# A change to a kernel

A Trainium2 kernel in raw Bass. Each change is traced through the code before it is run; then its result is given, and at the end why.

## The inputs

From the reference program:

~~~python
kernel_name = 'mk_flamingo_gated_d1_seqx_r4_ed6da2'
~~~

The reference program's inputs, by name, type and shape:

~~~text
x: float32 [8, 512, 512]
ctx_2048: float32 [8, 1601, 512]
g_xattn: float32 [1]
g_ffn: float32 [1]
L0_xattn_wq: float32 [512, 512]
L0_xattn_bq: float32 [512]
L0_xattn_wkv: float32 [1024, 512]
L0_xattn_bkv: float32 [1024]
L0_xattn_wp: float32 [512, 512]
L0_xattn_bp: float32 [512]
L0_ffn_gate_w: float32 [32, 512]
L0_ffn_gate_bias: float32 [32]
L0_ffn_w1: float32 [32, 512, 256]
L0_ffn_w2: float32 [32, 256, 512]
L0_ffn_w3: float32 [32, 512, 256]
L0_ffn_shared_gate: float32 [512, 512]
L0_ffn_shared_up: float32 [512, 512]
L0_ffn_shared_down: float32 [512, 512]
~~~

## The kernel

This version passes the check below. Parts that the changes do not touch are left out, as marked.

~~~python
from contextlib import ExitStack
import concourse.bass as bass
from concourse import mybir
FP32, FP16, BF16, I32, U32 = (mybir.dt.float32, mybir.dt.float16, mybir.dt.bfloat16,
                              mybir.dt.int32, mybir.dt.uint32)
ALU = mybir.AluOpType
ACT = mybir.ActivationFunctionType
X_AXIS = mybir.AxisListType.X
B, N, D = 8, 512, 512
M = 1601
HEADS, DH = 16, 32
P = 128
TT = N // P
DC = D // P
KT = (M + P - 1) // P
GROUPS, GH = 4, 4
PIECES = 4
PIECE = [M // PIECES + (1 if i < M % PIECES else 0) for i in range(PIECES)]
PIECE_AT = [sum(PIECE[:i]) for i in range(PIECES)]
PAIRS = PIECES // 2
MAX_WIDE = [max(PIECE[2 * i:2 * i + 2]) for i in range(PAIRS)]
MAX_AT = [(PIECE_AT[2 * i], PIECE_AT[2 * i + 1] + PIECE[2 * i + 1] - MAX_WIDE[i]) for i in range(PAIRS)]
E, TOPK, EGROUPS, EPG, CAP, F, FS = 32, 4, 4, 8, 128, 256, 512
TOK = B * N
FSC, FC = FS // P, F // P
KSPLIT = 3 * DH
# ... lines 27 to 29 left out
CT_SLOTS = 3
SBANKS, NBANKS, HALVES = 2, 4, 3
# ... lines 32 to 38 left out
O_SCALE, O_ROUND, O_CLIP, O_INT, O_TURN, Y_AT = 3, (4, 5), (5, 6), (7, 8), 9, 10
H_STATS, H_STD, H_RSTD, H_NORM, LATE_HEADS = 0, 1, 2, (3, 4), 10
HALF_TILES = (range(TT // 2), range(TT // 2, TT))
# ... lines 42 to 47 stand in the diff
    return min(P, M - t * P)
def group(b, g):
    return b * GROUPS + g
def step_of(b, g, kt):
    return group(b, g) * KT + kt
def adds_before(s):
    return (s // KT) * len(POOL_STEPS) + POOL_STEPS.index(s % KT)
def key_tiles(b, g):
    return [("k", b, g, i) for i in range(PIECES)]
# ... lines 57 to 62 left out
def lead_tiles(b, g, kt):
    nb, ng = (b, g + 1) if g + 1 < GROUPS else (b + 1, 0)
# ... lines 65 to 67 left out
def fill_tiles(b, g, kt):
    nb, ng = (b, g + 1) if g + 1 < GROUPS else (b + 1, 0)
# ... lines 70 to 78 left out
    if g == 0 and b:
        tiles += [("v", b, t) for t in V_AT if V_AT[t] == kt]
        tiles += head_tiles(b - 1, GROUPS - 1) if kt == 2 else []
# ... lines 82 to 89 left out
    if g == GROUPS - 1 and b + 1 < B:
# ... lines 91 to 94 left out
def first_tiles():
    order = []
    for t in range(KT):
        order.append(("ctxT", 0, t))
        if values_after(t) is not None:
            order.append(("v", 0, values_after(t)))
    left = [("v", 0, t) for t in range(KT) if ("v", 0, t) not in order]
    return order + key_tiles(0, 0) + x_tiles(0) + [("q", 0, 0)] + left + max_tiles(0, 0) + [("maxT", 0, 0)]
# ... lines 103 to 115 stand in the diff
    def __init__(self):
        order = [("setup", name, c) for name in ("wqT", "wpT", "wkT", "wvT") for c in range(DC)]
        order += [("setup", "gateT"), ("setup", "swp")]
        order += first_tiles()
        for at in steps():
            order += lead_tiles(*at) + fill_tiles(*at)
        order += head_tiles(B - 1, GROUPS - 1) + [("hT", 0, c) for c in range(DC)] + [("logits", 0)]
        for f in range(B):
            order += ffn_tiles(f)
        order += [("hgT", 0)]
        for e in range(E):
            order += [("eg", e), ("eu", e)] + ([("hgT", e + 1)] if e + 1 < E else []) + [("ey", e)]
        assert len(set(order)) == len(order)
        self.banks, self.count, self.before = {}, {}, {}
        uses, held, at = [0] * NBANKS, [None] * NBANKS, 0
        for key in order:
# ... lines 132 to 142 left out
    def last_bank(self, *key):
        return self.banks[key][-1]
    def done(self, *key):
        return self.count[key]
class Steps:
    def __init__(self, engine, sem, wait_carrier=None):
        self.engine, self.sem, self.wait_carrier = engine, sem, wait_carrier
# ... lines 150 to 159 left out
def build(nc, x, ctx_in, g_xattn, g_ffn, wq, bq, wkv, bkv, wp, bp, gate_w, gate_bias, w1, w2, w3,
# ... lines 161 to 163 left out
    h_scr = nc.dram_tensor("h_rows", [TOK + CAP, D], FP32).ap()
    h_v = h_scr[0:TOK, :].rearrange("(b t p) d -> b p t d", p=P, t=TT)
    x1_scr = nc.dram_tensor("x1_rows", [TOK, D], FP32).ap()
    x1_v = x1_scr.rearrange("(b t p) d -> b p t d", p=P, t=TT)
    slot_scr = nc.dram_tensor("slot_rows", [CAP * E, 2], FP32).ap()
    slot_v = slot_scr.rearrange("(c e) w -> c e w", e=E)
# ... lines 170 to 172 left out
    ring = Ring()
    ctx = ExitStack()
    with ctx:
        def sb(name, shape, dt):
            return ctx.enter_context(nc.sbuf_tensor(name, shape, dt))
        def sem(name):
            return ctx.enter_context(nc.semaphore(name))
# ... lines 180 to 187 left out
        wqT = sb("wqT", [P, DC, D], BF16)
        wpT = sb("wpT", [P, DC, D], BF16)
        wkv_hi = sb("wkv_hi", [P, 2, DC, D], FP16)
        wkv_lo = sb("wkv_lo", [P, 2, DC, D], FP16)
# ... lines 192 to 195 left out
        swp_row = sb("swp_row", [P, D], FP32)
        bp_row = sb("bp_row", [P, D], FP32)
        bv_row = sb("bv_row", [P, D], FP32)
# ... lines 199 to 201 left out
        xin = sb("xin", [P, TT, D], FP32)
        work = sb("work", [P, TT, D], FP32)
        q_int = sb("q_int", [P, TT, D], BF16)
        qT_int = sb("qT_int", [P, DC, N], BF16)
        oT_int = sb("oT_int", [P, DC, N], BF16)
# ... lines 207 to 215 left out
        sx_row = sb("sx_row", [P, N], FP32)
        ctx_raw = sb("ctx_raw", [P, CT_SLOTS, D], FP32)
        ctx_hi_flat = sb("ctx_hi", [P, DC * M], FP16)
        ctx_hi = ctx_hi_flat[:, :].rearrange("p (c m) -> p c m", c=DC)
        ctx_lo_flat = sb("ctx_lo", [P, DC * M], FP16)
        ctx_lo = ctx_lo_flat[:, :].rearrange("p (c m) -> p c m", c=DC)
        v_sb = sb("v_sb", [P, KT, D], FP32)
        qf = sb("qf", [P, N], FP32)
        zero_rows = qf
        q_hi = sb("q_hi", [P, N], FP16)
        q_lo = sb("q_lo", [P, N], FP16)
        k_hi = sb("k_hi", [P, M], FP16)
# ... lines 228 to 234 stand in the diff
        probs = sb("probs", [P, HALVES, GH, N], FP32)
        oT_sb = sb("oT_sb", [P, N], FP32)
        sum_sb = sb("sum_sb", [P, N], FP32)
        gate_raw = sum_sb[0:E, :]
        prob_acc = sb("prob_acc", [P, GH, N], FP32)
        rsum = sb("rsum", [P, TT, GH], FP32)
# ... lines 241 to 247 stand in the diff
        picked = v_sb[:, 9, :].rearrange("p (t k e) -> p t k e", t=TT, k=TOPK)
        scores, biased, masked, cum = (v_sb[:, 10, i * TT * E:(i + 1) * TT * E].rearrange("p (t e) -> p t e", t=TT)
                                       for i in range(4))
        top8 = v_sb[:, 11, 0:TT * E].rearrange("p (t q e) -> p t q e", t=TT, q=EGROUPS)
# ... lines 252 to 259 left out
        eidxf = sb("eidxf", [P, TT, TOPK], FP32)
        chosen = sb("chosen", [P, TT, E], BF16)
        carry = sb("carry", [P, E], FP32)
        pos = sb("pos", [P, TT, TOPK], FP32)
        over = sb("over", [P, TT, TOPK], FP32)
        slotf = sb("slotf", [P, TT, TOPK], FP32)
        slot = sb("slot", [P, TT, TOPK], I32)
        wk = sb("wk", [P, TT, TOPK], FP32)
        wsum = sb("wsum", [P, TT], FP32)
        wrec = sb("wrec", [P, TT], FP32)
        payload = sb("payload", [P, TT, TOPK, 2], FP32)
        slot_init = sb("slot_init", [P, E, 2], FP32)
        payload_i = payload[:, :, :, :].bitcast(I32)
        token = sb("token", [P, TT, TOPK], FP32)
# ... lines 274 to 284 stand in the diff
        e_y = [p_sb[:, 4 + u, :] for u in range(2)]
        e_act = p_sb[:, 6, :].rearrange("p (u f n) -> p u f n", u=2, f=FC)
        e_sig, e_gsil = p_sb[:, 7, 0:FC * P], p_sb[:, 7, FC * P:2 * FC * P]
        e_slots = slot_init
# ... lines 289 to 296 left out
        shared_in = sem("shared_in")
# ... lines 298 to 300 left out
        bank_full = [sem(f"bank_full{i}") for i in range(NBANKS)]
# ... lines 302 to 336 left out
        probs_ready = sem("probs_ready")
# ... lines 338 to 340 left out
        heads_copied = sem("heads_copied")
        sums_copied = sem("sums_copied")
# ... lines 343 to 350 stand in the diff
        act_ready = sem("act_ready")
        out_ready = sem("out_ready")
        out_written = sem("out_written")
# ... lines 354 to 360 stand in the diff
        e_act_ready = sem("e_act_ready")
        e_y_ready = sem("e_y_ready")
        rows_added = [sem(f"rows_added{h}") for h in range(2)]
        block = ctx.enter_context(nc.Block())
        def full(eng, *key):
            eng.wait_ge(bank_full[ring.last_bank(*key)], ring.done(*key))
            return r_ps[ring.bank(*key)]
        def free_of(*key):
            return bank_free[ring.last_bank(*key)]
        def wait_read(eng, *key):
            eng.wait_ge(free_of(*key), ring.done(*key))
        @block.sync
        def _(sp):
            w_v = {"wq": wq.rearrange("(r p) d -> p r d", p=P), "wp": wp.rearrange("(r p) d -> p r d", p=P),
                   "wk": wkv[0:D, :].rearrange("(r p) d -> p r d", p=P),
                   "wv": wkv[D:2 * D, :].rearrange("(r p) d -> p r d", p=P)}
            sp.dma_start(probs[:, 0], w_v["wq"]).then_inc(raw_w_in[0], DMA)
            sp.dma_start(probs[:, 1], w_v["wp"]).then_inc(raw_w_in[1], DMA)
            for dst, src in ((bq_col, bq), (bk_col, bkv[0:D])):
                sp.dma_start(dst[:, :], src.rearrange("(r p) -> p r", p=P), allow_slow_non_contiguous=True).then_inc(small_in, DMA)
            for dst, src in ((bp_row, bp), (bv_row, bkv[D:2 * D]), (gbias, gate_bias)):
                sp.dma_start(dst[:, :], src.rearrange("(o n) -> o n", o=1).to_broadcast([P, src.shape[0]])
                             ).then_inc(small_in, DMA)
            for i, g_ in enumerate((g_xattn, g_ffn)):
# ... lines 385 to 388 left out
            sp.dma_start(probs[:, 0], w_v["wk"]).then_inc(raw_w_in[0], DMA)
            sp.wait_ge(w_int_ready, 2)
            sp.dma_start(probs[:, 1], w_v["wv"]).then_inc(raw_w_in[1], DMA)
# ... lines 392 to 394 left out
            sp.dma_start(slot_v, slot_init[:, :, :]).then_inc(rows_init, DMA)
            def context_in(b, t):
                last = (b, t - CT_SLOTS) if t >= CT_SLOTS else (b - 1, t - CT_SLOTS + KT - (KT % CT_SLOTS))
                if t >= CT_SLOTS:
                    key = ("ctxT", b, t - CT_SLOTS)
                    sp.wait_ge(bank_full[ring.last_bank(*key)], ring.done(*key))
                elif b:
                    key = ("ctxT", b - 1, max(u for u in range(KT) if u % CT_SLOTS == t))
                    sp.wait_ge(bank_full[ring.last_bank(*key)], ring.done(*key))
                sp.dma_start(ctx_raw[0:rows(t), t % CT_SLOTS, :], ctx_in[b, t * P:t * P + rows(t), :]
                             ).then_inc(ctx_raw_in[t % CT_SLOTS], DMA)
            def stack_queries(b, g, heads):
                sp.wait_ge(q_split, group(b, g) + 1)
                for j in heads:
                    src = slice(j * DH, (j + 1) * DH)
                    for k, part in enumerate((q_hi, q_hi, q_lo)):
                        sp.dma_start(q_stack[k * DH:(k + 1) * DH, g % 2, j, :], part[src, :]).then_inc(stack_in[j], DMA)
            def stack_keys(b, g, heads):
                wait_read(sp, "k", b, g, PIECES - 1)
                for j in heads:
                    src = slice(j * DH, (j + 1) * DH)
                    for k, part in enumerate((k_hi, k_lo, k_hi)):
                        sp.dma_start(k_stack[k * DH:(k + 1) * DH, g % 2, j, :], part[src, :]).then_inc(stack_in[j], DMA)
# ... lines 418 to 426 left out
            def maxima_turned(b, g):
                sp.wait_ge(max_row_ready, group(b, g) + 1)
                sp.dma_start(q_stack[KSPLIT:KSPLIT + 1, g % 2, :, :].rearrange("o j n -> o (j n)"),
                             max_row[:, :]).then_inc(max_in, DMA)
            def rows_out(b):
                sp.wait_ge(h_ready, (b + 1) * TT)
                sp.dma_start(h_v[b], work[:, :, :]).then_inc(h_out, DMA)
                sp.dma_start(x1_v[b], xin[:, :, :]).then_inc(x1_out, DMA)
            for t in range(KT):
                if t == 1:
                    sp.dma_start(xin[:, :, :], x_v[0]).then_inc(x_in, DMA)
# ... lines 438 to 440 left out
            for b in range(B):
                for g in range(GROUPS):
                    if g == 0 and b:
                        sp.wait_ge(x_quantised, (b + 1) * TT)
                        sp.dma_start(xin[:, :, :], x_v[b - 1]).then_inc(x_again, DMA)
                    nb, ng = (b, g + 1) if g + 1 < GROUPS else (b + 1, 0)
# ... lines 447 to 450 left out
                    if g == 1 and b + 1 < B:
                        sp.wait_ge(x_quantised, (b + 1) * TT)
                        if b:
                            sp.wait_ge(x1_out, b * DMA)
                        sp.dma_start(xin[:, :, :], x_v[b + 1]).then_inc(x_in, DMA)
                        for t in range(CT_SLOTS):
                            context_in(b + 1, t)
                    if g == 2 and b + 1 < B:
                        for t in range(CT_SLOTS, KT):
# ... lines 460 to 502 stand in the diff
        def _(pe):
            def open_tile(*key):
                for k, count in ring.before[key]:
                    pe.wait_ge(bank_free[k], count)
                return r_ps[ring.bank(*key)]
            def close(last, *key):
                last.then_inc(bank_full[ring.last_bank(*key)], 1)
            pe.wait_ge(consts_ready, 1)
            for w, name in enumerate(("wqT", "wpT")):
# ... lines 512 to 517 left out
            for w, name in enumerate(("wkT", "wvT")):
                pe.wait_ge(raw_w_in[w], 2 * DMA)
                for c in range(DC):
                    ps = open_tile("setup", name, c)
                    for r in range(4):
                        last = nc.tensor.transpose(ps[:, r * P:(r + 1) * P], probs[:, w, r, c * P:(c + 1) * P], ident[:, :])
# ... lines 524 to 539 left out
            def tile(key):
# ... lines 541 to 590 left out
                elif kind == "max":
# ... lines 592 to 596 left out
                    for ps, at in zip(r_ps[ring.bank(*key):], MAX_AT[i]):
                        last = nc.tensor.matmul(ps[:, 0:w], q_stack[0:KSPLIT, g % 2, j, qt * P:(qt + 1) * P],
                                                k_stack[0:KSPLIT, g % 2, j, at:at + w], start=True, stop=True)
# ... lines 600 to 618 left out
                elif kind == "y":
# ... lines 620 to 622 left out
                    ps = open_tile(*key)
                    for c in range(DC):
                        last = nc.tensor.matmul(ps[:, :], oT_int[:, c, t * P:(t + 1) * P], wpT[:, c, :],
# ... lines 626 to 632 stand in the diff
                elif kind == "logits":
                    for c in range(DC):
                        wait_read(pe, "hT", b, c)
                    ps = open_tile(*key)
                    for t in range(TT):
                        for c in range(DC):
                            last = nc.tensor.matmul(ps[:, t * E:(t + 1) * E], hT[:, c, t * P:(t + 1) * P], gateT[:, c, :],
                                                    start=(c == 0), stop=(c == DC - 1))
                elif kind in ("gate", "up"):
                    wt, f = (sg if kind == "gate" else su), key[2]
                    ps = open_tile(*key)
                    for c in range(DC):
                        last = nc.tensor.matmul(ps[:, :], wt[:, c, f * P:(f + 1) * P], hT[:, c, :],
                                                start=(c == 0), stop=(c == DC - 1))
                elif kind == "cum":
# ... lines 648 to 653 left out
                elif kind == "total":
# ... lines 655 to 657 left out
                elif kind == "down":
                    t = key[2]
                    pe.wait_ge(act_ready, b * FSC + FSC)
                    ps = open_tile(*key)
                    for f in range(FSC):
                        last = nc.tensor.matmul(ps[:, :], actT[:, f, t * P:(t + 1) * P], sd[:, f, :],
                                                start=(f == 0), stop=(f == FSC - 1))
                close(last, *key)
            def scores_of(s, g, j):
# ... lines 667 to 670 left out
                if s * GH + j >= SBANKS:
                    pe.wait_ge(probs_ready, s * GH + j - SBANKS + 1)
                nc.tensor.matmul(s_ps[j % SBANKS][0:w, :], k_stack[:, g % 2, j, kt * P:kt * P + w],
                                 q_stack[:, g % 2, j, :], start=True, stop=True).then_inc(scores_ready, 1)
            def heads_of(s):
# ... lines 676 to 681 left out
                pe.wait_ge(probs_ready, s * GH + GH)
# ... lines 683 to 723 left out
            last_step = step_of(B - 1, GROUPS - 1, KT - 1)
            heads_of(last_step)
            sums_of(last_step)
            accumulated_sums(B * GROUPS - 1)
            for key in head_tiles(B - 1, GROUPS - 1) + [("hT", 0, c) for c in range(DC)] + [("logits", 0)]:
                tile(key)
            pe.wait_ge(shared_in, 3 * DMA)
# ... lines 731 to 733 left out
            def rows_transposed(e):
                pe.wait_ge(e_rows_in[e % UN], (e // UN + 1) * DMA)
                ps = open_tile("hgT", e)
                for c in range(DC):
                    last = nc.tensor.transpose(ps[:, c * P:(c + 1) * P], e_rows[e % UN][:, c * P:(c + 1) * P], ident[:, :])
# ... lines 739 to 760 stand in the diff
        def _(act):
            act.wait_ge(small_in, 8 * DMA)
            act.wait_ge(rounder_ready, 1)
            nc.scalar.activation(tanhs[:, :], tanhs[:, :], ACT.Tanh).then_inc(tanh_ready, 1)
            for w, name in enumerate(("wqT", "wpT")):
                dst = (wqT, wpT)[w]
                for c in range(DC):
                    ps = full(act, "setup", name, c)[:, :].bitcast(BF16)
                    nc.scalar.copy(dst[:, c, :], ps[:, 0:D]).then_inc(free_of("setup", name, c), 1)
            for w, name in enumerate(("wkT", "wvT")):
                for c in range(DC):
                    ps = full(act, "setup", name, c)
                    nc.scalar.copy(wkv_hi[:, w, c, :], ps[:, :]).then_inc(w_hi_ready, 1)
            ps = full(act, "setup", "gateT")
            nc.scalar.copy(gateT[:, :, :].rearrange("p c e -> p (c e)"), ps[:, 0:DC * E]).then_inc(free_of("setup", "gateT"), 1)
            def deviations(ready, count, done):
                act.wait_ge(ready, count)
                nc.scalar.activation(std[:, :], mv[:, :, 1], ACT.Sqrt, bias=eps[:, :]).then_inc(done, 1)
            def normalised(dst, tiles, ready, count, done):
                act.wait_ge(ready, count)
                for t in tiles:
                    nc.scalar.activation(dst[:, t, :], xin[:, t, :], ACT.Identity, scale=rstd[:, t:t + 1],
                                         bias=shift[:, t:t + 1]).then_inc(done, 1)
            def rounded(src, tiles, ready, count, done):
                act.wait_ge(ready, count)
                for t in tiles:
                    nc.scalar.activation(src[:, t, :], src[:, t, :], ACT.Identity, scale=inv[:, t:t + 1],
                                         bias=rounder[:, 0:1]).then_inc(done, 1)
            def integers(src, tiles, ready, count, done):
                for t in tiles:
                    act.wait_ge(ready, count + t + 1)
                    nc.scalar.activation(q_int[:, t, :], src[:, t, :], ACT.Identity, bias=rounder[:, 1:2]).then_inc(done, 1)
# ... lines 793 to 808 left out
            def h_part(b, at):
                if at == H_STD:
                    deviations(h_var_ready, b + 1, h_std_ready)
                for half, tiles in enumerate(HALF_TILES):
                    if at == H_NORM[half]:
                        normalised(work, tiles, h_rstd_ready, b + 1, h_ready)
            def tile(key):
                kind, b = key[0], key[1]
                if kind == "ctxT":
                    t = key[2]
                    w = rows(t)
                    ps = full(act, *key)
                    nc.scalar.copy(ctx_hi[:, :, t * P:t * P + w],
                                   ps[:, :].rearrange("p (c m) -> p c m", c=DC)[:, :, 0:w]).then_inc(ctx_hi_ready, 1)
                elif kind == "k":
                    g, i = key[2:]
                    at, w = PIECE_AT[i], PIECE[i]
                    if i == 0 and group(b, g):
                        for j in range(GH):
                            act.wait_ge(stack_in[j], group(b, g) * 6 * DMA)
                    ps = full(act, *key)
                    nc.scalar.activation(k_hi[:, at:at + w], ps[:, 0:w], ACT.Identity,
                                         bias=bk_col[:, g:g + 1]).then_inc(k_hi_ready, 1)
                elif kind == "maxT":
                    ps = full(act, *key)
                    nc.scalar.mul(max_row[:, :], ps[0:GH * TT, 0:P], -1.0).then_inc(max_row_ready, 1)
                    act.wait_ge(max_row_ready, group(b, key[2]) + 1)
                    act.sem_inc(free_of(*key), 1)
                elif kind == "xT":
                    ps = full(act, *key)[:, :].bitcast(BF16)
                    nc.scalar.copy(qT_int[:, key[2], :], ps[:, 0:N]).then_inc(free_of(*key), 1)
                elif kind == "sx":
                    ps = full(act, *key)
                    nc.scalar.copy(sx_row[:, :], ps[:, :]).then_inc(free_of(*key), 1)
                elif kind == "oiT":
                    ps = full(act, *key)[:, :].bitcast(BF16)
                    nc.scalar.copy(oT_int[:, key[2], :], ps[:, 0:N]).then_inc(free_of(*key), 1)
                elif kind == "hT":
                    ps = full(act, *key)
                    nc.scalar.copy(hT[:, key[2], :], ps[:, :]).then_inc(free_of(*key), 1)
                elif kind == "logits":
                    if b:
                        act.wait_ge(scores_read, b)
                    ps = full(act, *key)
                    nc.scalar.activation(scores[:, :, :].rearrange("p t e -> p (t e)"), ps[:, 0:TT * E],
                                         ACT.Sigmoid).then_inc(free_of(*key), 1)
                elif kind == "gate":
                    f = b * FSC + key[2]
                    ps = full(act, *key)
                    if f:
                        act.wait_ge(act_ready, f)
                    nc.scalar.activation(sig[:, :], ps[:, :], ACT.Sigmoid).then_inc(sig_ready, 1)
            def exp_of(s, j):
# ... lines 862 to 869 left out
                nc.scalar.activation(probs[0:w, slot, j, :], s_ps[j % SBANKS][0:w, :], ACT.Exp).then_inc(probs_ready, 1)
# ... lines 871 to 916 left out
            for e in range(E):
                ps = full(act, "eg", e)
                nc.scalar.activation(e_sig[:, :], ps[:, 0:FC * P], ACT.Sigmoid).then_inc(e_sig_ready, 1)
# ... lines 920 to 922 left out
        def _(dve):
# ... lines 924 to 952 left out
            for w, scale in enumerate((swq, swp)):
# ... lines 954 to 957 left out
                quantise(probs[:, w], scale).then_inc(w_int_ready, 1)
# ... lines 959 to 979 left out
            def inverse_std(done, n, ready):
                dve.wait_ge(done, n)
# ... lines 982 to 985 left out
            def clip_rows(src, tiles, ready, count, done):
                for t in tiles:
                    dve.wait_ge(ready, count + t + 1)
                    V.tensor_scalar(src[:, t, :], src[:, t, :], ROUND + 127.0, ROUND - 127.0, ALU.min, ALU.max).then_inc(done, 1)
# ... lines 990 to 1007 left out
            def h_part(b, at):
                if at == H_STATS:
                    step.settle()
                    variances(h_var_ready)
                elif at == H_RSTD:
                    inverse_std(h_std_ready, b + 1, h_rstd_ready)
            def tile(key):
# ... lines 1015 to 1023 left out
                elif kind == "v":
# ... lines 1025 to 1027 left out
                    V.tensor_tensor(v_sb[0:w, t, :], ps[0:w, :], bv_row[0:w, :], ALU.add).then_inc(free_of(*key), 1)
# ... lines 1029 to 1044 left out
                elif kind == "k":
                    g, i = key[2:]
                    at, w = PIECE_AT[i], PIECE[i]
                    dve.wait_ge(k_hi_ready, group(b, g) * PIECES + i + 1)
# ... lines 1049 to 1062 left out
                elif kind == "y":
# ... lines 1064 to 1070 left out
                    step.mark(V.tensor_tensor(xin[:, t, :], xin[:, t, :], work[:, t, :], ALU.add))
            def heads_out(b, g):
                if g == 0 and b:
                    dve.wait_ge(h_out, b * DMA)
# ... lines 1075 to 1079 left out
                for t in range(TT):
                    last = V.tensor_tensor(
                        work[:, t, g * P:(g + 1) * P].rearrange("p (j d) -> p j d", j=GH),
# ... lines 1083 to 1092 left out
            for b, g, kt in steps():
# ... lines 1094 to 1098 left out
                    o_part(b - 1, kt)
                if g == 1 and b:
                    h_part(b - 1, kt)
# ... lines 1102 to 1108 stand in the diff
                step.settle()
                step.carry_wait()
                for t in range(TT):
                    for q in range(EGROUPS):
                        step.mark(V.max(top8[:, t, q, :], biased[:, t, q * EPG:(q + 1) * EPG]))
                step.settle()
                step.mark(V.tensor_tensor(gsum[:, :, 0:EGROUPS], top8[:, :, :, 0], top8[:, :, :, 1], ALU.add))
                step.settle()
                step.carry_wait()
                for t in range(TT):
                    step.mark(V.max(gtop[:, t, :], gsum[:, t, :]))
                step.settle()
                step.carry_wait()
# ... lines 1122 to 1128 stand in the diff
                    step.mark(V.tensor_tensor(geq[:, :, k, :], lane[:, 0:EGROUPS].unsqueeze(1).to_broadcast([P, TT, EGROUPS]),
                                              gidxf[:, :, k:k + 1].to_broadcast([P, TT, EGROUPS]), ALU.is_equal))
                step.settle()
                step.mark(V.tensor_tensor(gmask[:, :, :], geq[:, :, 0, :], geq[:, :, 1, :], ALU.add))
                step.settle()
                step.mark(V.tensor_tensor(masked[:, :, :].rearrange("p t (q e) -> p (t q) e", q=EGROUPS),
                                          biased[:, :, :].rearrange("p t (q e) -> p (t q) e", q=EGROUPS),
                                          gmask[:, :, :].rearrange("p t q -> p (t q)").unsqueeze(2).to_broadcast([P, TT * EGROUPS, EPG]),
                                          ALU.mult))
                step.settle()
                step.carry_wait()
                for t in range(TT):
                    step.mark(V.max(etop[:, t, :], masked[:, t, :]))
                step.settle()
                step.carry_wait()
# ... lines 1144 to 1150 stand in the diff
                    step.mark(V.tensor_tensor(onehot[:, t, :, :], lane[:, :].unsqueeze(1).to_broadcast([P, TOPK, E]),
                                              eidxf[:, t, :].unsqueeze(2).to_broadcast([P, TOPK, E]), ALU.is_equal))
                step.settle()
                with nc.allow_low_precision("counts of 0 and 1") if hasattr(nc, "allow_low_precision") else ExitStack():
                    V.tensor_reduce(out=chosen[:, :, :], in_=onehot[:, :, :, :].rearrange("p t k e -> p t e k"),
                                    op=ALU.add, axis=X_AXIS).then_inc(chosen_ready, 1)
                for t in range(TT):
                    step.mark(V.tensor_tensor(picked[:, t, :, :], onehot[:, t, :, :],
# ... lines 1159 to 1165 stand in the diff
                step.settle()
                step.mark(V.tensor_scalar(wsum[:, :], wsum[:, :], 1e-20, None, ALU.add))
                step.settle()
                step.mark(V.reciprocal(wrec[:, :], wsum[:, :]))
                step.settle()
                dve.wait_ge(payload_free, f + 1)
# ... lines 1172 to 1178 stand in the diff
                V.tensor_tensor(gsil[:, :], pg[:, :], sig[:, :], ALU.mult).then_inc(free_of("gate", f, c), 1)
                wait_read(dve, "gate", f, c)
                if f and c == 0:
                    full(dve, "down", f - 1, TT - 1)
                pu = full(dve, "up", f, c)
# ... lines 1184 to 1218 stand in the diff
                step.settle()
# ... lines 1220 to 1227 stand in the diff
            for e in range(E):
                u = e % UN
                dve.wait_ge(e_sig_ready, e + 1)
                pg = r_ps[ring.bank("eg", e)]
                V.tensor_tensor(e_gsil[:, :], pg[:, 0:FC * P], e_sig[:, :], ALU.mult).then_inc(free_of("eg", e), 1)
                wait_read(dve, "eg", e)
                pu = full(dve, "eu", e)
                V.tensor_tensor(e_act[:, u % 2, :, :].rearrange("p f n -> p (f n)"), pu[:, 0:FC * P], e_gsil[:, :], ALU.mult
# ... lines 1236 to 1238 left out
                dve.wait_ge(e_slots_in, DMA)
# ... lines 1240 to 1242 left out
                ps = full(dve, "ey", e)
                V.tensor_scalar(e_y[u % 2][:, :], ps[:, :], e_slots[:, e, 1:2], tanhs[:, 1:2], ALU.mult, ALU.mult
                                ).then_inc(e_y_ready, 1)
                dve.wait_ge(e_y_ready, e + 1)
                dve.sem_inc(free_of("ey", e), 1)
        @block.gpsimd
        def _(pool):
# ... lines 1250 to 1271 left out
            def add_probs(s):
# ... lines 1273 to 1276 left out
                for j in range(GH):
                    pool.wait_ge(probs_ready, s * GH + j + 1)
# ... lines 1279 to 1281 left out
                    else:
                        pool.wait_ge(probs_added, (n - 1) * GH + j + 1)
                        last = G.tensor_tensor(prob_acc[:, j, :], prob_acc[:, j, :], probs[:, slot, j, :], ALU.add)
                    last.then_inc(probs_added, 1)
            def add_bias(b):
                pool.wait_ge(x_again, (b + 1) * DMA)
                for t in range(TT):
                    last = G.tensor_tensor(xin[:, t, :], xin[:, t, :], bp_row[:, :], ALU.add)
# ... lines 1290 to 1292 left out
            for b, g, kt in steps():
                if kt in POOL_STEPS:
                    add_probs(step_of(b, g, kt))
# ... lines 1296 to 1298 left out
            for f in range(B):
# ... lines 1300 to 1305 left out
                step.mark(G.tensor_scalar(token[:, :, :], token[:, :, :], float(N), None, ALU.add))
                pool.wait_ge(route_ready, f + 1)
                step.carry_wait()
                for t in range(TT):
                    for k in range(TOPK):
                        G.indirect_dma_start(out=slot_scr, out_offset=bass.IndirectOffsetOnAxis(ap=slot[:, t, k:k + 1], axis=0),
                                             in_=payload[:, t, k, :], in_offset=None, bounds_check=E * CAP - 1,
                                             oob_is_err=False).then_inc(slots_written, DMA)
# ... lines 1314 to 1324 stand in the diff
                                     bounds_check=TOK + CAP - 1, oob_is_err=True).then_inc(e_rows_in[e % UN], DMA)
            def add_rows(e):
                pool.wait_ge(e_y_ready, e + 1)
                for h in range(2):
# ... lines 1329 to 1331 left out
                    G.indirect_dma_start(out=out,
                                         out_offset=bass.IndirectOffsetOnAxis(ap=e_slots[:, e, 0:1].bitcast(I32), axis=0),
                                         in_=e_y[e % 2][:, h * HALF:(h + 1) * HALF], in_offset=None, element_offset=h * HALF,
                                         bounds_check=TOK + CAP - 1, oob_is_err=True,
# ... lines 1336 to 1341 stand in the diff
                add_rows(e)
            for h in range(2):
# ... lines 1344 to 1347 left out
def kernel(**inputs):
# ... lines 1349 to 1357 left out
    out = nc.dram_tensor("out_rows", (TOK + CAP, D), FP32, kind="ExternalOutput").ap()
    by = dict(zip(_INS, args))
# ... lines 1360 to 1364 left out
    return r.results[0]["out_rows"][0:TOK].reshape(B, N, D)
~~~

## The check

Each version is built for the chip and then run in the instruction-level simulator with its race detector on. The run must end, and the outputs must be finite and agree with the reference within bounds. A version can fail by a data race, a semaphore race, a deadlock, NaN or inf, wrong values, a read of memory that it has not written, or a refusal by the build. The simulator fills memory that was never written with NaN and refuses most reads of bytes that still belong to an earlier tile. The race detector takes semaphore waits and drains, with what follows from them, as order. Queue order serves between TensorE's matmuls and transposes, except in the row-tile case below; on another engine it does not order a compute instruction's write after an earlier compute instruction's read, whatever the distance. It also counts as data races, when nothing orders them, two engines on one PSUM bank and 32-partition quadrant, reads included; two matmuls from different row tiles of one tiling mode into one bank and quadrant; and two Pool instructions in which different Q7 cores both read or both write the same 16 partitions, the cores being counted from each operand's start partition. A wait on an engine's compute instruction covers its earlier compute instructions. Most reads of SBUF or PSUM bytes last written under another tensor's name are refused, padding included.

## Change 1, to the kernel above

~~~diff
--- before.py
+++ after.py
@@ -42,6 +42,7 @@
 FIRST_X = 1
 UN = 4
 AHEAD = UN - 1
+HOMES, EARLY_HOMES, FREE_HOMES = 9, 7, 5
 HALF = D // 2
 DMA = 16
 def rows(t):
@@ -103,13 +104,13 @@
 def gate_tiles(f):
     return [(name, f, c) for c in range(FSC) for name in ("gate", "up")]
 def ffn_tiles(f):
-    order = gate_tiles(f)
+    gates = gate_tiles(f)
+    order = gates[0:4] + [("cum", f), ("total", f)] + gates[4:]
     if f == 0:
         order += [("oiT", B - 1, c) for c in range(DC)] + [("y", B - 1, t) for t in range(TT)]
-    order += [("cum", f), ("total", f)]
-    order += [("hT", f + 1, c) for c in range(DC)] if f + 1 < B else []
-    order += [("down", f, t) for t in range(TT)]
-    return order + ([("logits", f + 1)] if f + 1 < B else [])
+    if f + 1 < B:
+        order += [("hT", f + 1, c) for c in range(DC)] + [("logits", f + 1)]
+    return order + [("down", f, t) for t in range(TT)]
 def steps():
     return [(b, g, kt) for b in range(B) for g in range(GROUPS) for kt in range(KT)]
 class Ring:
@@ -228,7 +229,8 @@
         k_lo = sb("k_lo", [P, M], FP16)
         k_flat = sb("k_flat", [P, 2 * GH * M], FP16)
         k_stack = k_flat[0:KSPLIT + 1, :].rearrange("p (r j m) -> p r j m", r=2, j=GH)
-        q_stack = sb("q_stack", [KSPLIT + 1, 2, GH, N], FP16)
+        q_stack_full = sb("q_stack", [P, 2, GH, N], FP16)
+        q_stack = q_stack_full[0:KSPLIT + 1, :, :, :]
         piece_max = sb("piece_max", [P, GH * TT, PIECES], FP32)
         row_max = sb("row_max", [P, GH * TT], FP32)
         max_row = sb("max_row", [GH * TT, P], FP16)
@@ -241,7 +243,7 @@
         hT, actT = probs[:, 0], probs[:, 1]
         sg, su, sd = (k_flat[:, i * 2 * DC * FS:(i + 1) * 2 * DC * FS].bitcast(FP32).rearrange("p (c n) -> p c n", c=DC)
                       for i in range(3))
-        h_in = (prob_acc[:, :, :], probs[:, 2])
+        h_in = (ctx_lo_flat[:, 0:2 * TT * D].bitcast(FP32).rearrange("p (t d) -> p t d", t=TT), probs[:, 2])
         x1_in = (v_sb[:, 0:TT, :], v_sb[:, TT:2 * TT, :])
         sig, gsil = oT_sb, sum_sb
         onehot = v_sb[:, 8, :].rearrange("p (t k e) -> p t k e", t=TT, k=TOPK)
@@ -274,11 +276,25 @@
         def part(buf, first, count, pattern, **sizes):
             return buf[:, first:first + count, :].rearrange(pattern, **sizes)
         w_len = DC * F
-        homes = [c[:, 0:6 * w_len].bitcast(FP32) for c in (ctx_hi_flat, ctx_lo_flat)]
-        homes += [v_sb[:, i * 6:i * 6 + 6, :].rearrange("p a n -> p (a n)") for i in range(2)]
-        e_w1 = [h[:, 0:w_len].rearrange("p (c f) -> p c f", c=DC) for h in homes]
-        e_w3 = [h[:, w_len:2 * w_len].rearrange("p (c f) -> p c f", c=DC) for h in homes]
-        e_w2 = [h[:, 2 * w_len:3 * w_len].rearrange("p (f d) -> p f d", f=FC) for h in homes]
+        def blocks_of(flat, numbers):
+            return [flat[:, i * 2 * w_len:(i + 1) * 2 * w_len].bitcast(FP32) for i in numbers]
+        free_blocks = blocks_of(ctx_hi_flat, range(3)) + blocks_of(ctx_lo_flat, [2])
+        for split in (wkv_hi, wkv_lo):
+            free_blocks += blocks_of(split[:, :, :, :].rearrange("p w c n -> p (w c n)"), range(2))
+        free_blocks += blocks_of(q_stack_full[:, :, :, :].rearrange("p r j n -> p (r j n)"), range(2))
+        for turned in (wqT, qT_int):
+            free_blocks += blocks_of(turned[:, :, :].rearrange("p c n -> p (c n)"), [0])
+        free_blocks += [prob_acc[:, 2 * i:2 * i + 2, :].rearrange("p j n -> p (j n)") for i in range(2)]
+        free_blocks += [ctx_raw[:, 0:2, :].rearrange("p s n -> p (s n)")]
+        late_blocks = [rows_[:, 2 * i:2 * i + 2, :].rearrange("p t n -> p (t n)") for rows_ in (xin, work) for i in range(2)]
+        for turned in (wpT, oT_int):
+            late_blocks += blocks_of(turned[:, :, :].rearrange("p c n -> p (c n)"), [0])
+        v_blocks = [v_sb[:, 2 * i:2 * i + 2, :].rearrange("p a n -> p (a n)") for i in range(6)]
+        homes = free_blocks + late_blocks + v_blocks
+        assert len(free_blocks) == 3 * FREE_HOMES and len(homes) == 3 * HOMES
+        e_w1 = [h.rearrange("p (c f) -> p c f", c=DC) for h in homes[0::3]]
+        e_w3 = [h.rearrange("p (c f) -> p c f", c=DC) for h in homes[1::3]]
+        e_w2 = [h.rearrange("p (f d) -> p f d", f=FC) for h in homes[2::3]]
         p_sb = probs[:, :, :, :].rearrange("p a b n -> p (a b) n")
         e_rows = [p_sb[:, 0, :], p_sb[:, 1, :], oT_sb[:, :], sum_sb[:, :]]
         e_rowsT = part(p_sb, 2, 2, "p u (c n) -> p u c n", c=DC)
@@ -343,8 +359,8 @@
         h_ready = sem("h_ready")
         h_out = sem("h_out")
         x1_out = sem("x1_out")
-        h_back = sem("h_back")
-        x1_back = sem("x1_back")
+        h_back = [sem(f"h_back{i}") for i in range(2)]
+        x1_back = [sem(f"x1_back{i}") for i in range(2)]
         scores_read = sem("scores_read")
         sig_ready = sem("sig_ready")
         chosen_ready = sem("chosen_ready")
@@ -354,7 +370,7 @@
         route_ready = sem("route_ready")
         slots_written = sem("slots_written")
         payload_free = sem("payload_free")
-        e_w_in = [sem(f"e_w_in{u}") for u in range(UN)]
+        e_w_in = [sem(f"e_w_in{u}") for u in range(HOMES)]
         e_slots_in = sem("e_slots_in")
         e_rows_in = [sem(f"e_rows_in{u}") for u in range(UN)]
         e_sig_ready = sem("e_sig_ready")
@@ -460,43 +476,58 @@
                             context_in(b + 1, t)
                     if nb < B:
                         maxima_turned(nb, ng)
-            def ffn_in(f):
+            def h_in_of(f):
                 if f >= 2:
                     key = ("hT", f - 2, DC - 1)
                     sp.wait_ge(bank_full[ring.last_bank(*key)], ring.done(*key))
+                sp.wait_ge(h_out, (f + 1) * DMA)
+                sp.dma_start(h_in[f % 2], h_v[f]).then_inc(h_back[f % 2], DMA)
+            def x1_in_of(f):
+                if f >= 2:
                     sp.wait_ge(out_written, (f - 1) * DMA)
-                sp.wait_ge(h_out, (f + 1) * DMA)
                 sp.wait_ge(x1_out, (f + 1) * DMA)
-                sp.dma_start(h_in[f % 2], h_v[f]).then_inc(h_back, DMA)
-                sp.dma_start(x1_in[f % 2], x1_v[f]).then_inc(x1_back, DMA)
+                sp.dma_start(x1_in[f % 2], x1_v[f]).then_inc(x1_back[f % 2], DMA)
+            def shared_weights_in(wt, src):
+                sp.dma_start(wt[:, :, :], src.rearrange("(c p) n -> p c n", p=P)).then_inc(shared_in, DMA)
             sp.wait_ge(x_quantised, B * TT)
             sp.dma_start(xin[:, :, :], x_v[B - 1]).then_inc(x_again, DMA)
+            key = ("k", B - 1, GROUPS - 1, PIECES - 1)
+            sp.wait_ge(bank_full[ring.last_bank(*key)], ring.done(*key))
+            h_in_of(0)
+            sp.wait_ge(probs_ready, step_of(B - 1, GROUPS - 1, 0) * GH)
+            shared_weights_in(sg, shared_gate)
             sp.wait_ge(acc_summed, B * GROUPS)
-            ffn_in(0)
-            for wt, src in ((sg, shared_gate), (su, shared_up), (sd, shared_down)):
-                sp.dma_start(wt[:, :, :], src.rearrange("(c p) n -> p c n", p=P)).then_inc(shared_in, DMA)
+            shared_weights_in(su, shared_up)
+            h_in_of(1)
+            shared_weights_in(sd, shared_down)
+            for f in range(2):
+                x1_in_of(f)
             rows_out(B - 1)
             def expert_weights_in(e):
-                u = e % UN
+                u = e % HOMES
                 sp.dma_start(e_w1[u], w1_v[e]).then_inc(e_w_in[u], DMA)
                 sp.dma_start(e_w3[u], w3_v[e]).then_inc(e_w_in[u], DMA)
                 sp.dma_start(e_w2[u], w2_v[e]).then_inc(e_w_in[u], DMA)
             for f in range(B):
-                if f + 1 < B:
-                    ffn_in(f + 1)
-                if f == B - 2:
-                    expert_weights_in(0)
-                    expert_weights_in(1)
+                if 2 <= f + 1 < B:
+                    h_in_of(f + 1)
+                    x1_in_of(f + 1)
+                if f == 1:
+                    sp.wait_ge(h_out, B * DMA)
+                    sp.wait_ge(x1_out, B * DMA)
+                if 1 <= f <= EARLY_HOMES:
+                    expert_weights_in(f - 1)
+                if f == B - 1:
+                    sp.wait_ge(slots_written, B * TT * TOPK * DMA)
+                    sp.dma_start(e_slots[:, :, :], slot_v).then_inc(e_slots_in, DMA)
                 sp.wait_ge(out_ready, f + 1)
                 sp.dma_start(out_v[f], x1_in[f % 2]).then_inc(out_written, DMA)
             sp.wait_ge(out_written, B * DMA)
             sp.wait_ge(route_ready, B)
-            expert_weights_in(2)
-            expert_weights_in(3)
-            sp.wait_ge(slots_written, B * TT * TOPK * DMA)
-            sp.dma_start(e_slots[:, :, :], slot_v).then_inc(e_slots_in, DMA)
-            for e in range(UN, E):
-                key = ("ey", e - UN)
+            for e in range(EARLY_HOMES, HOMES):
+                expert_weights_in(e)
+            for e in range(HOMES, E):
+                key = ("ey", e - HOMES)
                 sp.wait_ge(bank_full[ring.last_bank(*key)], ring.done(*key))
                 expert_weights_in(e)
         @block.tensor
@@ -626,7 +657,7 @@
                                                 start=(c == 0), stop=(c == DC - 1))
                 elif kind == "hT":
                     c = key[2]
-                    pe.wait_ge(h_back, (b + 1) * DMA)
+                    pe.wait_ge(h_back[b % 2], (b // 2 + 1) * DMA)
                     ps = open_tile(*key)
                     for t in range(TT):
                         last = nc.tensor.transpose(ps[:, t * P:(t + 1) * P], h_in[b % 2][:, t, c * P:(c + 1) * P], ident[:, :])
@@ -739,22 +770,22 @@
                 close(last, "hgT", e)
             rows_transposed(0)
             for e in range(E):
-                u = e % UN
-                pe.wait_ge(e_w_in[u], (e // UN + 1) * 3 * DMA)
+                u = e % HOMES
+                pe.wait_ge(e_w_in[u], (e // HOMES + 1) * 3 * DMA)
                 wait_read(pe, "hgT", e)
                 for name, wt in (("eg", e_w1), ("eu", e_w3)):
                     ps = open_tile(name, e)
                     for f in range(FC):
                         for c in range(DC):
                             last = nc.tensor.matmul(ps[:, f * P:(f + 1) * P], wt[u][:, c, f * P:(f + 1) * P],
-                                                    e_rowsT[:, u % 2, c, :], start=(c == 0), stop=(c == DC - 1))
+                                                    e_rowsT[:, e % 2, c, :], start=(c == 0), stop=(c == DC - 1))
                     close(last, name, e)
                 if e + 1 < E:
                     rows_transposed(e + 1)
                 pe.wait_ge(e_act_ready, e + 1)
                 ps = open_tile("ey", e)
                 for f in range(FC):
-                    last = nc.tensor.matmul(ps[:, :], e_act[:, u % 2, f, :], e_w2[u][:, f, :],
+                    last = nc.tensor.matmul(ps[:, :], e_act[:, e % 2, f, :], e_w2[u][:, f, :],
                                             start=(f == 0), stop=(f == FC - 1))
                 close(last, "ey", e)
         @block.scalar
@@ -1102,7 +1133,7 @@
             heads_out(B - 1, GROUPS - 1)
             for at in (O_SCALE,) + O_CLIP:
                 o_part(B - 1, at)
-            def scores_in_groups():
+            def scores_in_groups(f):
                 wait_read(dve, "logits", f)
                 step.mark(V.tensor_tensor(biased[:, :, :], scores[:, :, :],
                                           gbias[:, :].unsqueeze(1).to_broadcast([P, TT, E]), ALU.add))
@@ -1122,7 +1153,7 @@
                 for t in range(TT):
                     step.mark(V.max_index(gidx[:, t, :], gtop[:, t, :], gsum[:, t, :]))
                 step.settle()
-            def best_groups_and_experts():
+            def best_groups_and_experts(f):
                 step.mark(V.tensor_copy(gidxf[:, :, :], gidx[:, :, 0:2]))
                 step.settle()
                 for k in range(2):
@@ -1144,7 +1175,7 @@
                 for t in range(TT):
                     step.mark(V.max_index(eidx[:, t, :], etop[:, t, :], masked[:, t, :]))
                 step.settle()
-            def expert_masks():
+            def expert_masks(f):
                 step.mark(V.tensor_copy(eidxf[:, :, :], eidx[:, :, 0:TOPK]))
                 step.settle()
                 for t in range(TT):
@@ -1159,7 +1190,7 @@
                                               scores[:, t, :].unsqueeze(1).to_broadcast([P, TOPK, E]), ALU.mult))
                 step.settle()
                 dve.sem_inc(scores_read, 1)
-            def expert_weights():
+            def expert_weights(f):
                 step.mark(V.tensor_reduce(out=wk[:, :, :], in_=picked[:, :, :, :], op=ALU.add, axis=X_AXIS))
                 step.settle()
                 step.mark(V.tensor_reduce(out=wsum[:, :], in_=wk[:, :, :], op=ALU.add, axis=X_AXIS))
@@ -1172,7 +1203,7 @@
                 for t in range(TT):
                     step.mark(V.tensor_scalar(payload[:, t, :, 1], wk[:, t, :], wrec[:, t:t + 1], 2.0, ALU.mult, ALU.mult))
                 step.settle()
-            def swiglu(c):
+            def swiglu(f, c):
                 n = f * FSC + c + 1
                 dve.wait_ge(sig_ready, n)
                 pg = r_ps[ring.bank("gate", f, c)]
@@ -1184,35 +1215,24 @@
                 V.tensor_tensor(actT[:, c, :], pu[:, :], gsil[:, :], ALU.mult).then_inc(act_ready, 1)
                 dve.wait_ge(act_ready, n)
                 dve.sem_inc(free_of("up", f, c), 1)
-            def add_shared(t):
+            def add_shared(f, t):
                 ps = full(dve, "down", f, t)
                 x1 = x1_in[f % 2]
                 V.scalar_tensor_tensor(out=x1[:, t, :], in0=ps[:, :], scalar=tanhs[:, 1:2], in1=x1[:, t, :],
                                        op0=ALU.mult, op1=ALU.add).then_inc(free_of("down", f, t), 1)
-            for f in range(B):
-                for c, part in enumerate((scores_in_groups, best_groups_and_experts, expert_masks, expert_weights)):
-                    swiglu(c)
-                    part()
-                if f == 0:
-                    for t in range(TT):
-                        tile(("y", B - 1, t))
-                    for at in (H_STATS, H_RSTD):
-                        h_part(B - 1, at)
+            def slots_of_experts(f):
                 ps = full(dve, "cum", f)
                 V.tensor_tensor(cum[:, :, :], ps[:, 0:TT * E].rearrange("p (t e) -> p t e", t=TT),
                                 carry[:, :].unsqueeze(1).to_broadcast([P, TT, E]), ALU.add).then_inc(free_of("cum", f), 1)
                 wait_read(dve, "cum", f)
                 ps = full(dve, "total", f)
                 V.tensor_tensor(carry[:, :], ps[:, 0:E], carry[:, :], ALU.add).then_inc(free_of("total", f), 1)
-                dve.wait_ge(x1_back, (f + 1) * DMA)
                 for t in range(TT):
                     step.mark(V.tensor_tensor(picked[:, t, :, :], onehot[:, t, :, :],
                                               cum[:, t, :].unsqueeze(1).to_broadcast([P, TOPK, E]), ALU.mult))
                 step.settle()
-                add_shared(0)
                 step.mark(V.tensor_reduce(out=pos[:, :, :], in_=picked[:, :, :, :], op=ALU.add, axis=X_AXIS))
                 step.settle()
-                add_shared(1)
                 step.mark(V.tensor_scalar(over[:, :, :], pos[:, :, :], float(CAP), float(2 * E * CAP), ALU.is_ge, ALU.mult))
                 step.mark(V.scalar_tensor_tensor(out=slotf[:, :, :], in0=pos[:, :, :], scalar=float(E), in1=eidxf[:, :, :],
                                                  op0=ALU.mult, op1=ALU.add))
@@ -1220,8 +1240,24 @@
                 if f:
                     dve.wait_ge(payload_free, f + 1)
                 V.tensor_tensor(slot[:, :, :], slotf[:, :, :], over[:, :, :], ALU.add).then_inc(route_ready, 1)
-                for t in range(2, TT):
-                    add_shared(t)
+            routing = (scores_in_groups, best_groups_and_experts, expert_masks, expert_weights)
+            for part in routing:
+                part(0)
+            for f in range(B):
+                for c in range(FSC):
+                    swiglu(f, c)
+                    if c == FSC // 2 - 1:
+                        slots_of_experts(f)
+                if f == 0:
+                    for t in range(TT):
+                        tile(("y", B - 1, t))
+                    for at in (H_STATS, H_RSTD):
+                        h_part(B - 1, at)
+                dve.wait_ge(x1_back[f % 2], (f // 2 + 1) * DMA)
+                for t in range(TT):
+                    if f + 1 < B:
+                        routing[t](f + 1)
+                    add_shared(f, t)
                 for t in range(TT):
                     wait_read(dve, "down", f, t)
                 dve.sem_inc(out_ready, 1)
@@ -1314,11 +1350,12 @@
                 pool.wait_ge(slots_written, (f + 1) * TT * TOPK * DMA)
                 pool.sem_inc(payload_free, 1)
             pool.wait_ge(h_out, B * DMA)
-            pool.wait_ge(out_written, B * DMA)
             pool.wait_ge(e_slots_in, DMA)
+            pool.wait_ge(act_ready, B * FSC)
             def gather(e):
-                key = ("ey", e - UN) if e >= UN else ("down", B - 1, TT - 1)
-                pool.wait_ge(bank_full[ring.last_bank(*key)], ring.done(*key))
+                if e >= UN:
+                    key = ("ey", e - UN)
+                    pool.wait_ge(bank_full[ring.last_bank(*key)], ring.done(*key))
                 step.carry_wait()
                 G.indirect_dma_start(out=e_rows[e % UN][:, :], out_offset=None, in_=h_scr,
                                      in_offset=bass.IndirectOffsetOnAxis(ap=e_slots[:, e, 0:1].bitcast(I32), axis=0),
@@ -1336,6 +1373,7 @@
                                          compute_op=ALU.add).then_inc(rows_added[h], DMA)
             for e in range(AHEAD):
                 gather(e)
+            pool.wait_ge(out_written, B * DMA)
             for e in range(E):
                 if e + AHEAD < E:
                     gather(e + AHEAD)
~~~

### Trace

**Step 1. Hunks in order.**
- Constants HOMES=9, EARLY_HOMES=7, FREE_HOMES=5.
- `ffn_tiles`: cum/total move between gates c=1 and c=2. logits(f+1) moves ahead of down(f).
- `q_stack` becomes a 97-partition view of `q_stack_full` [128,2,4,512].
- `h_in[0]` moves from prob_acc to ctx_lo_flat 0:4096.
- Expert weight homes are rebuilt from 27 blocks.
- h_back and x1_back become pairs, and e_w_in has 9 members.
- SP: `ffn_in` is split, shared weights load earlier, experts 0 to 6 load inside the f loop, and the slot table loads at f=7.
- PE: new semaphores, and `e % HOMES`.
- Vector: routing for f+1 runs inside f, and `slots_of_experts` runs after c=1.
- Pool: gathers wait for act_ready, and out_written moves before the adds.

**Step 2. Blocks and shapes.** w_len = 4*256 = 1024, so a block is 2048 16-bit elements. ctx_hi has 6404 elements, and blocks 0 to 2 end at 6144. ctx_lo block 2 is 4096:6144, while h_in[0] ends at 2*4*512 = 4096: disjoint. wkv_hi, wkv_lo and q_stack_full hold 4096 each, giving two blocks apiece. wqT, qT_int, wpT and oT_int hold 2048 each. Free blocks: 3+1+4+2+2+2+1 = 15 = 3*5. Late: 4+2 = 6. v: 6. The total of 27 = 3*9 satisfies the assert. The wider q_stack costs no extra bytes per partition, and its rows 97 to 127 are written by the weight DMA before PE reads them. The tensors keep one name each.

**Step 3. h_in[0] in ctx_lo.** Can a projection still read ctx_lo? v tiles of b=7 are filled before that key in PE order. A wait on that matmul covers earlier PE reads. `sp.wait_ge(h_out, (f + 1) * DMA)` covers the DRAM rows.

**Step 4. sg before the last group ends.** sg is k_flat 0:4096. Half r=0 is 0:6404, and the last group g=3 uses r=1 from 6404. SP waits probs_ready 31*13*4 = 1612, so all exps of g=2 have finished and so have their score matmuls. su spans 4096:8192 and crosses into r=1, but it follows `sp.wait_ge(acc_summed, B * GROUPS)`. The instruction that raises acc_summed is left out. The printed PE order puts `accumulated_sums` after heads_of and sums_of of the last step, and the old code guarded the same bytes with it. PE's last reads of probs[:,2] (h_in[1]) and v_sb 0:8 come before it too.

**Step 5. h_back and x1_back counts.** f=0 and f=2 use h_back[0] at 16 and 32. PE waits (b//2+1)*16. h_in_of(2) is issued only after hT(0,3), so two loads never fill one count. For x1, f=2 waits out_written 16, when only out(0) has been issued. f=7 waits 96 = 6*16, when outs 0 to 5 have been issued at SP trip 6. Every count is exact.

**Step 6. PE, ScalarE and Vector at f=0.** Vector runs routing(0), which needs logits(0), issued before the ffn. PE issues gate/up 0, gate/up 1, cum, total. Vector does swiglu 0 and 1, then reads cum and total: same order. Then come gate/up 2 and 3, oiT, y, hT(1), logits(1), down(0). Vector does swiglu 2 and 3, y, h_part, x1_back[0], then routing[0](1), which waits for logits(1). PE has that ahead of down(0,0), so no cycle forms. hT(1) needs h_back[1], loaded before rows_out(7). ScalarE's loop is left out, but its gate, oiT, hT, logits order is the same in the old and new lists. Its h_part part needs h_var_ready, which Vector raises before routing(1).

**Step 7. Middle and last trips.** At f=3, hT(4) needs SP's h_in_of(4), issued after out_ready 3, which comes from f=2: no cycle. ScalarE overwrites hT only after the PE transposes, which follow all gates of f, and down reads actT rather than hT. logits(4) waits scores_read 4: expert_masks 0 to 3 have run. At f=7 no routing runs and only down remains.

**Step 8. Vector buffers shared by routing(f+1) and slots(f).** Does expert_masks(f+1) overwrite `onehot`, `eidxf` or `chosen` too early? In slots_of_experts(f), the picked product, the pos reduction and the slotf operation are each followed by `step.settle()`. Vector also waited for cum and total, PE's reads of chosen. carry is written by the total add, and later waits on Vector instructions cover it before cum(f+1) reads it. actT(f+1) still waits for down(f, 3).

**Step 9. payload.** expert_weights(f+1) waits payload_free f+2. Where the first increment is made is left out. The unchanged f=0 wait for 1 precedes route_ready 1, so one increment must precede scatter 0. After scatter f the count is f+2. Pool needs route_ready f+1, raised earlier in the same trip f, so Vector's wait ends. The slot write at f+1 waits for the same count. Pool has then seen all 16 scatters land.

**Step 10. Early expert loads.** Experts 0 to 6 load at f=1 to 7, after `sp.wait_ge(h_out, B * DMA)` and x1_out B. By then y(7) has been read, so wqT, qT_int, wpT, oT_int, ctx_raw, wkv, q_stack and prob_acc have no PE reader left. xin and work were last read by normalisation and rows_out(7), both covered. Homes 7 and 8 lie in v_sb. They follow out_written B (x1_in rows) and route_ready B, whose Vector instruction is after every read of v_sb 8 to 11. Reloading e=9 waits for ey(0). e_w_in[u] reaches 48, then 96, only one load set at a time.

**Step 11. Slot table at SP f=7.** The wait is 8*16*16 = 2048. Pool's last scatter needs slots_of_experts(7), which needs h_in(7) and gates, issued at SP trip 6. No later SP line is needed. Pool's own scatters waited on the initial rows, and the DMA lands in slot_init before e_slots_in.

**Step 12. Early gathers.** e_rows[0] and [1] lie in hT chunks, e_rows[2] is sig, e_rows[3] is gsil. `pool.wait_ge(act_ready, B * FSC)` = 32 means that swiglu(7,3) has finished. PE has then finished the last up matmul, and with it every hT read, and sig and gsil have been consumed. down(7) still reads actT, probs[:,1], which no gather touches. e_rowsT, e_act and e_y are written after PE tiles that follow down. The adds into out rows still follow out_written. Here `e % 2` equals Vector's `u % 2`, since 4 is even.

**Step 13. Weighing.** No fault was followed to an end. The riskiest new access is the gather into hT and sig while down(7) runs, closed by the act_ready wait at 32. Next is the h_in[1] and v_sb load, closed by acc_summed, whose raising line is unseen. The forecast is a pass, with leftover risk in the unprinted ScalarE loop and payload_free start.

Verdict before the run: it passes the check (chance of passing: 83 in 100).

### Result

The version passed the check. It also gave the right result on a Trainium2 chip.

## Why change 1 passed

A near version failed with a semaphore race:

~~~text
SemaphoreRace: PE (I-16377) waits for semaphore $164 h_back >= 16, which can be met by SP (I-1327) (incremented it to 16) and also by SP (I-1333) (incremented it to 32): on hardware the wait may pass after either.
~~~

From that version to this one:

~~~diff
--- before.py
+++ after.py
@@ -360,6 +360,6 @@
         h_out = sem("h_out")
         x1_out = sem("x1_out")
-        h_back = sem("h_back")
-        x1_back = sem("x1_back")
+        h_back = [sem(f"h_back{i}") for i in range(2)]
+        x1_back = [sem(f"x1_back{i}") for i in range(2)]
         scores_read = sem("scores_read")
         sig_ready = sem("sig_ready")
@@ -482,10 +482,10 @@
                     sp.wait_ge(bank_full[ring.last_bank(*key)], ring.done(*key))
                 sp.wait_ge(h_out, (f + 1) * DMA)
-                sp.dma_start(h_in[f % 2], h_v[f]).then_inc(h_back, DMA)
+                sp.dma_start(h_in[f % 2], h_v[f]).then_inc(h_back[f % 2], DMA)
             def x1_in_of(f):
                 if f >= 2:
                     sp.wait_ge(out_written, (f - 1) * DMA)
                 sp.wait_ge(x1_out, (f + 1) * DMA)
-                sp.dma_start(x1_in[f % 2], x1_v[f]).then_inc(x1_back, DMA)
+                sp.dma_start(x1_in[f % 2], x1_v[f]).then_inc(x1_back[f % 2], DMA)
             def shared_weights_in(wt, src):
                 sp.dma_start(wt[:, :, :], src.rearrange("(c p) n -> p c n", p=P)).then_inc(shared_in, DMA)
@@ -658,5 +658,5 @@
                 elif kind == "hT":
                     c = key[2]
-                    pe.wait_ge(h_back, (b + 1) * DMA)
+                    pe.wait_ge(h_back[b % 2], (b // 2 + 1) * DMA)
                     ps = open_tile(*key)
                     for t in range(TT):
@@ -1254,5 +1254,5 @@
                     for at in (H_STATS, H_RSTD):
                         h_part(B - 1, at)
-                dve.wait_ge(x1_back, (f + 1) * DMA)
+                dve.wait_ge(x1_back[f % 2], (f // 2 + 1) * DMA)
                 for t in range(TT):
                     if f + 1 < B:
~~~

The easiest place to break is the pair of early loads. SP now issues `h_in_of(0)` and `h_in_of(1)` with no wait on PE's `hT` tiles between them, so both can be in flight before PE's first `hT` wait.

The near version put both on one `h_back`. Its message says PE's wait for `>= 16` can be met by SP I-1327 (to 16) or I-1333 (to 32). These are the loads of f=0 and f=1: the message gives only instruction ids, but the DMA in `h_in_of` is the only printed line that raises `h_back`, and 16 and 32 are its first two counts.

The skill page on DMA gives the chip side: engines finish independently, so a later load's increments can fill an earlier load's count. It advises one semaphore per in-flight slot.

`h_back[f % 2]` with `(b // 2 + 1) * DMA` does that. The next load on the same member, `h_in_of(2)`, first waits for `("hT", 0, DC - 1)`, so PE's wait for 16 has already passed.

`x1_back` has the same form, and `x1_in_of(2)` waits for `out_written`. No run shows a single `x1_back` failing.

In the old kernel one `h_back` was enough for these two loads. `rows_out(B - 1)` stood between them, and its `h_ready` wait needs the `y` tiles, which PE issues after `hT` of f=0.

The trace in hindsight. Step 5 decided it: it placed f=0 and f=2 on `h_back[0]` at 16 and 32 and closed the reuse with hT(0,3). The recount agrees: x1 of f=2 waits for 16, and x1 of f=7 waits for 96 = 6*16. Step 5 did not say that a shared semaphore would race, and step 13 ranked another access as riskiest.



Step 4 rested on the unprinted line that raises `acc_summed`, step 6 on the unprinted ScalarE loop, and step 9 on the unprinted first `payload_free` increment. The simulator pass settles these for the checker, and the correct chip run agrees.

To carry over. When a change moves two DMA loads so that both can be in flight before the first consumer's wait, check that each has its own semaphore or that the wait counts both, and that the next load on each semaphore is ordered after the wait for the previous one or after the increments which that wait counts.
